# A change to a kernel

A Trainium2 kernel in raw Bass. Each change is traced through the code before it is run; then its result is given, and at the end why.

## The kernel

This version passes the check below. Parts that the changes do not touch are left out, as marked.

~~~python
from contextlib import ExitStack
import concourse.bass as bass
from concourse import mybir
F32 = mybir.dt.float32
F32R = mybir.dt.float32r
U32 = mybir.dt.uint32
I32 = mybir.dt.int32
ACT = mybir.ActivationFunctionType
ALU = mybir.AluOpType
AX = mybir.AxisListType
P = 128
B, T, D = 2, 2048, 256
KD = D // P
TS = 512
NS = T // TS
NJ = TS // P
# ... lines 17 to 20 left out
E0, NE = 14, 16
IN0, SH0, IN1 = 176, 352, 96
NB, NB1 = 80, 48
HM, PH, NST = 48, 64, 128
DI = HM * PH
NCT = DI // P
NR = 4
MLP_W = 2 * KD * P + D
MP_IN, MP_OUT = 2 * KD * P, D
MP_VEC = MP_IN + MP_OUT
MP_CS = MP_VEC + 8
MP_ST = MP_CS + 4
# ... lines 33 to 43 left out
def mm3(pe, out, w, x, first=True, last=True):
# ... lines 45 to 48 left out
class Phase:
# ... lines 50 to 55 left out
    def clear(self):
        first = self.pool[0].num
# ... lines 58 to 62 left out
def rsqrt(act, ph, out, x, eps, name):
    act.activation(out, x, ACT.Ln, bias=eps).then_inc(ph[name + "_ln"], 1)
    need(act, ph, **{name + "_ln": 1})
    act.activation(out, out, ACT.Exp, scale=-0.5).then_inc(ph[name], 1)
def program(nc, xT, table, gla_w, gla_wo, wbc, moe0, ffn0, moe1, mamba, a_dram, outT):
    ctx = ExitStack()
    with ctx:
        pool = [ctx.enter_context(nc.semaphore(f"sig{i}")) for i in range(118)]
        assert [s.num for s in pool] == list(range(pool[0].num, pool[0].num + len(pool)))
        def sb(name, shape, dt=F32, where=ctx):
            return where.enter_context(nc.sbuf_tensor(name, shape, dt))
        bank = ctx.enter_context(nc.psum_tensor("bank", [P, 8, TS], F32))
        tab = sb("tab", [P, TABLE_W])
        def col(name):
            a, b = _cols[name]
            return tab[:, a:b]
# ... lines 79 to 89 stand in the diff
        wo_dram = nc.dram_tensor("ssm_wo_scaled", (NCT, P, MP_OUT), F32, kind="Internal").ap()
        a_drams = (a_dram, nc.dram_tensor("a_scratch1", (HM, T), F32, kind="Internal").ap())
        ea_drams = tuple(nc.dram_tensor(f"ea_scratch{b}", (HM, T), F32, kind="Internal").ap() for b in range(B))
        dec_dram = nc.dram_tensor("dec_scratch", (B * NS * HM * NJ,), F32, kind="Internal").ap()
        f_dram = nc.dram_tensor("f_scratch", (B * NS, 2, P, KD, TS), F32, kind="Internal").ap()
        ffn_dram = nc.dram_tensor("ffn_split", (ffn0.shape[0] + -(-SH0 // P), P, 2 * MLP_W), F32, kind="Internal").ap()
        acc_dram = nc.dram_tensor("acc_scratch", (B, P, KD, T), F32, kind="Internal").ap()
        rows_dram = nc.dram_tensor("rows_scratch", (B * T, D), F32, kind="Internal").ap()
        sorted_dram = nc.dram_tensor("sorted_scratch", (NB * P, D), F32, kind="Internal").ap()
# ... lines 99 to 110 stand in the diff
            ("b_tok", [P, B * T // P, NST]),
            ("c_feat", [P, B * T]),
            ("cb", [P, B * T // P, P]),
            ("a_tok", [P, B * T // P, HM]),
            ("w_tok", [P, B * T // P, HM]))}
        with ExitStack() as own:
            disp1 = {n: sb("disp1_" + n, shape, dt, own) for n, shape, dt in (
                ("place", [P, 2, B * T // P], U32), ("weight", [P, 2, B * T // P], F32), ("expert", [P, B * NB1], I32))}
# ... lines 119 to 126 stand in the diff
    def eg(a):
        return a.rearrange("p (e g) -> p e g", e=E)
# ... lines 129 to 131 left out
    HB = past[0].shape[1]
    blocks, upto_b, first, starts, parts = (count[:, i] for i in range(5))
# ... lines 134 to 142 left out
    dve.tensor_tensor(below, upto, total, ALU.subtract).then_inc(p, 1)
# ... lines 144 to 158 left out
    for i in range(2):
        dve.tensor_reduce(numbers[:, 0, i * HB:(i + 1) * HB].unsqueeze(2), past[i], AX.X, ALU.add).then_inc(p, 1)
    dve.tensor_tensor(ge(pos), ge(ranks), eg(below).rearrange("p e g -> p g e"), ALU.add).then_inc(p, 1)
    dve.tensor_tensor(pick, pick, one, ALU.subtract).then_inc(p, 1)
    made(19)
    dve.tensor_scalar(out["expert"], numbers[:, 0], float(E - 1), 0.0, ALU.min, ALU.add).then_inc(p, 1)
    dve.tensor_tensor(ge(pos), ge(pos), starts.unsqueeze(1).broadcast_to([P, NG, E]), ALU.add).then_inc(p, 1)
# ... lines 166 to 171 left out
    dve.tensor_reduce(found[:, 0].unsqueeze(2), ge(sel), AX.X, ALU.add).then_inc(p, 1)
    dve.tensor_reduce(found[:, 1].unsqueeze(2), ge(total), AX.X, ALU.add).then_inc(p, 1)
    dve.tensor_reduce(out["weight"][:, 0].unsqueeze(2), ge(mask), AX.X, ALU.add).then_inc(p, 1)
    dve.tensor_reduce(out["weight"][:, 1].unsqueeze(2), ge(upto), AX.X, ALU.add).then_inc(p, 1)
# ... lines 176 to 182 stand in the diff
    NX = -(-SH0 // P)
    NT = NF + NX
    NG = G * NJ
    MLP, RF = MLP_W, 3
    with ExitStack() as own:
        def sb(name, shape, dt=F32):
            return own.enter_context(nc.sbuf_tensor("l0_" + name, shape, dt))
# ... lines 190 to 195 left out
        ph = Phase(nc, pool)
# ... lines 197 to 233 left out
        group = h[:].rearrange("p k t -> p (k t)").rearrange("p (r d) -> p r d", d=D)
# ... lines 235 to 249 left out
        ph = Phase(nc, pool)
# ... lines 251 to 253 left out
        def done(eng, name, g, per=1):
            if g >= 0:
                eng.wait_ge(ph[name], (g + 1) * per)
        def has(g):
            return 0 <= g < G
# ... lines 259 to 272 left out
        def split_in(eng, n):
            shared = min(max(0, n + 1 - NF), NX)
# ... lines 275 to 280 stand in the diff
            def _(sp):
                def fetch(n):
# ... lines 283 to 285 left out
                    if n < NF:
                        sp.dma_start(s_raw[:, 0:MLP], ffn0[n]).then_inc(ph["s_raw"], 16)
                    elif n < NT:
                        if len(parts_of(n - NF)) < 8:
                            done(sp, "s_zero", 0)
                        for r, i in enumerate(parts_of(n - NF)):
                            for q in range(2 * KD):
                                sp.dma_start(s_raw[:, q * P + r * 16:q * P + r * 16 + 16],
                                             moe0[i, :, q * P + 8 * E0:(q + 1) * P]).then_inc(ph["s_raw"], 16)
                            sp.dma_start(s_raw[r * 16:r * 16 + 16, 2 * KD * P:MLP],
                                         moe0[i, 8 * E0:P, 2 * KD * P:MLP]).then_inc(ph["s_raw"], 16)
                    else:
                        sp.dma_start(s_raw[:], m_dram[n - NT, :, 0:MP_CS]).then_inc(ph["s_raw"], 16)
                def keep(n):
# ... lines 300 to 302 left out
                    if n < NT:
                        sp.dma_start(ffn_dram[n], s_out[:].bitcast(F32)).then_inc(ph["s_kept"], 16)
                    else:
                        sp.dma_start(wi_dram[n - NT], s_out[:, 0:2 * MP_IN].bitcast(F32)).then_inc(ph["s_kept"], 16)
                        sp.dma_start(wo_dram[n - NT], s_out[:, 2 * MP_IN:2 * MP_IN + MP_OUT].bitcast(F32)).then_inc(ph["s_kept"], 16)
                def clear(a):
# ... lines 309 to 314 stand in the diff
                        split_kept(sp, t)
                    done(sp, "down", n - RF)
                    sp.dma_start(fw[:, n % RF, :].bitcast(F32), ffn_dram[t]).then_inc(ph[f"fw{n % RF}"], 16)
                for k in BEATS:
                    a, c, f = k, k - 1, k - 2
                    fetch(split_of(k, 0))
                    if has(k - 3):
                        bb, ts = at(k - 3)
                        done(sp, "evac", k - 3)
                        sp.dma_start(acc_dram[bb, :, :, ts], base[:, (k - 3) % 3]).then_inc(ph[f"kept{k % 3}"], 16)
# ... lines 325 to 331 left out
                    if has(a + 1) and a >= 0:
                        bb, ts = at(a + 1)
                        done(sp, "base", a)
                        sp.dma_start(x[:], xT[bb, :, :, ts]).then_inc(ph["x"], 16)
# ... lines 336 to 339 left out
                        fetch(split_of(k, 3))
                        keep(split_of(k, 3))
# ... lines 342 to 347 stand in the diff
                            if t == 4:
# ... lines 349 to 352 left out
                bb, ts = at(G - 1)
                done(sp, "evac", G - 1)
                sp.dma_start(acc_dram[bb, :, :, ts], base[:, (G - 1) % 3]).then_inc(ph[f"kept{(G - 1) % 3}"], 16)
# ... lines 356 to 360 left out
            def _(pe):
# ... lines 362 to 484 left out
                def down(f, t):
# ... lines 486 to 786 left out
            def _(dve):
# ... lines 788 to 889 left out
                def place():
                    def flat(t, a, n):
                        return t.rearrange("p k t -> p (k t)")[:, a:a + n]
                    n = NG * E0
                    done(dve, "ranks", 0)
                    done(dve, "var", G - 1)
                    done(dve, "sq", G - 1)
                    done(dve, "mean", G - 1)
                    done(dve, "base", G - 1)
                    done(dve, "xn", G - 1)
                    HB = NB // 2
                    places(dve, ph["placed"], 0, E0, NG, one_all[:], pick_all[:], comb_all[:], bank[:, 4, 0:n], bank[:, 5, 0:n],
                           [flat(t, o, n) for t in (xc[:], sq[:], x[:]) for o in (0, TS)],
                           [flat(t, 0, HB * E0).rearrange("p (b e) -> p b e", e=E0) for t in (xn[:, G % 3], ln[:])],
                           numbers, count, found, 0.0, {"place": disp["place"][:], "weight": disp["weight"][:], "expert": disp["expert"][:]})
# ... lines 905 to 966 left out
                    dve.tensor_tensor(base[:, c % 3], bank[:, 0:2, :], base[:, c % 3], ALU.add).then_inc(ph["acc"], 1)
# ... lines 968 to 981 left out
                for k in BEATS:
# ... lines 983 to 1040 left out
                            second_low(c)
                    if has(f):
# ... lines 1043 to 1049 stand in the diff
    with ExitStack() as own:
        def sb(name, shape, dt=F32, where=own):
            return where.enter_context(nc.sbuf_tensor("ex_" + name, shape, dt))
        gu_hi, gu_lo = sb("gu_hi", [P, E0, KD, GU], F32R), sb("gu_lo", [P, E0, KD, GU], F32R)
        wd_hi, wd_lo = sb("wd_hi", [HH, E0, 2, D], F32R), sb("wd_lo", [HH, E0, 2, D], F32R)
# ... lines 1055 to 1061 stand in the diff
            def tile_of(i, k):
                return raw[:, i % RG, 2 * k * P:2 * (k + 1) * P].rearrange("p (m c) -> p m c", m=2)[:, :, 0:E0 * Q]\
                    .rearrange("p m (e f) -> p m e f", e=E0)
            with nc.Block(no_gpsimd_drain=True) as block:
# ... lines 1066 to 1089 stand in the diff
                        dve.wait_ge(ph["high"], 2 * (i + 1))
# ... lines 1091 to 1100 stand in the diff
            x = sb("x", [P, RX, D], F32, blocks)
            x_hi, x_lo = sb("x_hi", [P, 2, KD, P], F32R, blocks), sb("x_lo", [P, 2, KD, P], F32R, blocks)
            th, h = sb("th", [P, 2, IN0], F32, blocks), sb("h", [P, 2, IN0], F32, blocks)
            h_hi, h_lo = sb("h_hi", [HH, 2, 2, P], F32R, blocks), sb("h_lo", [HH, 2, 2, P], F32R, blocks)
            y = sb("y", [P, RO, D], F32, blocks)
            XT, UG, HT, OUT = 0, 2, 4, 6
            ph = Phase(nc, pool)
            def done(eng, name, n):
                if n >= 0:
                    eng.wait_ge(ph[name], n + 1)
            def has(n):
                return 0 <= n < NB
# ... lines 1113 to 1115 left out
            with nc.Block(no_gpsimd_drain=True) as block:
# ... lines 1117 to 1134 left out
                def _(pe):
# ... lines 1136 to 1160 left out
                    def down(n):
# ... lines 1162 to 1241 left out
def front(nc, pool, bank, wbc, acc_dram, rows_out, sorted_dram, f_dram, a_drams, ea_drams, dec_dram, disp, disp1, swdge,
          st, x_all, col, colk):
    G = B * NS
    NG = NS * NJ
    with ExitStack() as own:
        def sb(name, shape, dt=F32):
            return own.enter_context(nc.sbuf_tensor("fr_" + name, shape, dt))
# ... lines 1249 to 1251 left out
        ph = Phase(nc, pool)
        with nc.sbuf_tensor("fr_bc_raw", [P, KD, D], F32) as w_raw, nc.Block(no_gpsimd_drain=True) as block:
# ... lines 1254 to 1271 left out
        RA = 3
        acc = sb("acc", [P, RA, KD, TS])
# ... lines 1274 to 1287 left out
        ph = Phase(nc, pool)
        def done(eng, name, g, per=1):
            if g >= 0:
                eng.wait_ge(ph[name], (g + 1) * per)
        def has(g):
            return 0 <= g < G
# ... lines 1294 to 1305 left out
        with nc.Block(no_gpsimd_drain=True) as block:
# ... lines 1307 to 1539 left out
            def _(dve):
                for k in BEATS:
# ... lines 1542 to 1604 left out
                    if has(c):
# ... lines 1606 to 1615 left out
                        dve.tensor_tensor(dt, lnu, d, ALU.add).then_inc(ph["sp"], 1)
# ... lines 1617 to 1635 left out
                        dve.tensor_tensor(rest.rearrange("p (j t) -> p j t", j=NJ),
                                          a3[:, :, P - 1:P].broadcast_to([HM, NJ, P]), a3, ALU.subtract).then_inc(ph["rest"], 1)
                        done(dve, "cb_ps", c)
                        dve.tensor_tensor(st["cb"][:, js, :], bank[:, 4, :].rearrange("p (j t) -> p j t", j=NJ),
                                          col("causal128").unsqueeze(1).broadcast_to([P, NJ, P]), ALU.mult).then_inc(ph["cb"], 1)
                    bb = routed(k + 1)
                    if bb is not None:
                        done(dve, "ranks", bb)
                        js = slice(bb * NG, (bb + 1) * NG)
                        spare = ring[:].rearrange("p a j c d -> p (a j c d)") if bb else \
                            x_all[:, (NS + 1) * NJ:, :].rearrange("p j d -> p (j d)")
                        n, m = NG * NE, NB1 // 2 * NE
                        places(dve, ph["place"], bb * PLACE_OPS, NE, NG, one_all[:, js, :], pick_all[:, js, :], comb_all[:, js, :],
                               bank[:, 7, 0:NG * NE], bank[:, 7, NG * NE:2 * NG * NE], [spare[:, i * n:(i + 1) * n] for i in range(6)],
                               [spare[:, 6 * n + i * m:6 * n + (i + 1) * m].rearrange("p (b e) -> p b e", e=NE) for i in range(2)], numbers, count, found, float(bb * NB1 * P),
# ... lines 1651 to 1657 stand in the diff
    N = B * NB1
    NG = NS * NJ
    with ExitStack() as own:
        def sb(name, shape, dt=F32, where=own):
            return where.enter_context(nc.sbuf_tensor("ey_" + name, shape, dt))
        gu_hi, gu_lo = sb("gu_hi", [P, NE, KD, GU], F32R), sb("gu_lo", [P, NE, KD, GU], F32R)
        wd_hi, wd_lo = sb("wd_hi", [HH, NE, D], F32R), sb("wd_lo", [HH, NE, D], F32R)
        RG = 4
        with ExitStack() as setup:
            raw = sb("raw", [P, RG, 2 * KD * P], F32, setup)
            wd_all = sb("wd_all", [P, NE, D], F32, setup)
            wd_raw = wd_all[0:HH]
            more = wd_all[:].rearrange("p e d -> p (e d)").rearrange("p (i w) -> p i w", i=NI - RG)
# ... lines 1671 to 1676 stand in the diff
                return place(i)[:, 2 * k * P:2 * (k + 1) * P].rearrange("p (m e f) -> p m e f", m=2, e=NE)
# ... lines 1678 to 1703 stand in the diff
            ph.clear()
        RX, RO = 4, 3
        x = sb("x", [P, RX, D])
        x_hi, x_lo = sb("x_hi", [P, 2, KD, P], F32R), sb("x_lo", [P, 2, KD, P], F32R)
        th, h = sb("th", [P, 2, HH]), sb("h", [P, 2, HH])
        h_hi, h_lo = sb("h_hi", [HH, 2, P], F32R), sb("h_lo", [HH, 2, P], F32R)
        y = sb("y", [P, RO, D])
        acc = sb("acc", [P, 2, KD, TS])
        ring = x_all[:, 0:4 * NJ, :].rearrange("p (a j c) d -> p a j c d", a=2, c=2)
        z = x_all[:, 4 * NJ:5 * NJ, :]
        IN, UG, HT, OUT, SUM = 0, 2, 4, 5, 6
        ph = Phase(nc, pool)
        def done(eng, name, n, per=1):
            if n >= 0:
                eng.wait_ge(ph[name], (n + 1) * per)
        def has(n):
            return 0 <= n < N
# ... lines 1721 to 1726 left out
        def sent(eng, b):
# ... lines 1728 to 1732 left out
        with nc.Block(no_gpsimd_drain=True) as block:
            @block.sync
            def _(sp):
                def fetch(g):
                    bb, ts = at(g)
# ... lines 1738 to 1740 left out
                def keep(g):
                    bb, ts = at(g)
# ... lines 1743 to 1769 left out
            def _(pe):
# ... lines 1771 to 1793 left out
                def down(n):
# ... lines 1795 to 1828 left out
            def _(act):
# ... lines 1830 to 1847 left out
                def first(g):
# ... lines 1849 to 1915 left out
                def add(g):
                    dve.wait_ge(ph[f"acc{g % 2}"], (g // 2 + 1) * 16)
                    done(dve, "turned", g)
                    dve.tensor_tensor(acc[:, g % 2], bank[:, SUM:SUM + KD, :], acc[:, g % 2], ALU.add).then_inc(ph["sum"], 1)
# ... lines 1920 to 1934 left out
def router_tiles(sb, tag):
    t = {n: sb(tag + n, [P, NJ, NE]) for n in ("lg", "sh", "ex", "pr", "bi", "pick", "one")}
    t["gate"] = sb(tag + "gate", [P, NJ, E0])
    t["m"] = sb(tag + "m", [P, NJ, 4])
    t["top"] = sb(tag + "top", [P, NJ, 8])
# ... lines 1940 to 1946 stand in the diff
        b_tok, c_feat, cb, a_tok, w_tok = (st[n] for n in ("b_tok", "c_feat", "cb", "a_tok", "w_tok"))
        G = B * NS
        N, R, HALF = G * NCT, 3, NCT // 2
# ... lines 1950 to 1952 left out
        ea = sb("ea", [P, R, TS])
# ... lines 1954 to 1961 stand in the diff
        xs = sb("xs", [P, 2, TS])
# ... lines 1963 to 1965 left out
        t1, t2 = sb("t1", [P, TS]), sb("t2", [P, 2, TS])
# ... lines 1967 to 1973 stand in the diff
        ph = Phase(nc, pool)
        def done(eng, name, g, per=1):
            if g >= 0:
                eng.wait_ge(ph[name], (g + 1) * per)
        def landed(eng, name, g, per=16):
            eng.wait_ge(ph[f"{name}{g % R}"], (g // R + 1) * per)
        def has(g):
            return 0 <= g < N
# ... lines 1982 to 1988 left out
        LAST = NCT - 1
        with nc.Block(no_gpsimd_drain=True) as block:
            @block.sync
            def _(sp):
                def weights_in(g):
                    done(sp, "zp", g - R)
                    sp.dma_start(wi[:, g % R, :].bitcast(F32), wi_dram[g % NCT]).then_inc(ph[f"wi{g % R}"], 16)
                def log_decay(g):
                    done(sp, "arg", g - R)
                    t, s = g % NCT, g // NCT
                    sp.dma_start(a_wide[:, g % R], a_drams[s // NS][2 * t:2 * t + 2, step(s)].partition_broadcast(P))\
                        .then_inc(ph[f"wide{g % R}"], 16)
                def since_start(g):
                    done(sp, "t1", g - R)
                    t, s = g % NCT, g // NCT
                    for h in range(2):
                        src = ea_drams[s // NS][2 * t + h:2 * t + h + 1, step(s)].rearrange("o t -> (o t)")
                        sp.dma_start(ea[h * PH:(h + 1) * PH, g % R], src.partition_broadcast(PH)).then_inc(ph[f"ea{g % R}"], 16)
                def weights_out(g):
                    done(sp, "out", g - R)
                    sp.dma_start(wo[:, g % R, :], wo_dram[g % NCT]).then_inc(ph[f"wo{g % R}"], 16)
                def inputs(s):
                    done(sp, "zp", (s - 1) * NCT - 1)
                    for i in range(2):
                        sp.dma_start(f[:, s % 2, i].bitcast(F32), f_dram[s, i]).then_inc(ph[f"f{s % 2}"], 16)
                def decays(s):
                    done(sp, "state", (s - 1) * NCT - 1, NJ)
                    sp.dma_start(dec[:, s % 2], dec_dram[s * HM * NJ:(s + 1) * HM * NJ].partition_broadcast(P))                        .then_inc(ph[f"dec{s % 2}"], 16)
                def sums(s):
# ... lines 2018 to 2036 stand in the diff
                    if has(k + 1):
                        since_start(k + 1)
# ... lines 2039 to 2053 left out
            def _(pe):
# ... lines 2055 to 2110 left out
                for k in BEATS:
# ... lines 2112 to 2120 left out
                    if k - 2 in (0, NS * NCT):
                        pe.wait_ge(ph["init"], 16 * (k // (NS * NCT) + 1))
# ... lines 2123 to 2132 left out
            def _(act):
                def convolve(g):
                    s, t = g // NCT, g % NCT
                    done(act, "xp", g)
                    act.wait_ge(ph["edge"], 2 * s + (t >= HALF) + 1)
# ... lines 2138 to 2144 stand in the diff
                    done(act, "zs", g - 1)
                    act.activation(tz[:], bank[:, Z, :], ACT.Tanh, scale=0.5).then_inc(ph["tz"], 1)
                def differences(g, h):
# ... lines 2148 to 2151 left out
                    for j in range(NJ):
                        i = act.activation(mt[:, h, chunk(j)], a_wide[:, g % R, h, chunk(j)], ACT.Relu,
                                           bias=a_tok[:, s * NJ + j, 2 * t + h:2 * t + h + 1], scale=-1.0)
                    if h:
                        i.then_inc(ph["arg"], 1)
                def tanh(g):
                    done(act, "tap", g, NR)
                    done(act, "x_tok", g - 1)
                    act.activation(bank[:, XT, :], cv[:], ACT.Tanh).then_inc(ph["th"], 1)
# ... lines 2161 to 2198 left out
            def _(pl):
# ... lines 2200 to 2205 left out
                def to_end(g):
# ... lines 2207 to 2209 left out
                    pl.tensor_tensor(xd[:].rearrange("p j (h c) -> p j h c", h=2),
                                     x_tok[:].rearrange("p j (h c) -> p j h c", h=2),
                                     w_tok[:, s * NJ:(s + 1) * NJ, 2 * t:2 * t + 2].unsqueeze(3)
                                     .broadcast_to([P, NJ, 2, PH]), ALU.mult).then_inc(ph["xd"], 1)
# ... lines 2214 to 2223 left out
                def squares(g):
# ... lines 2225 to 2227 left out
                    if t == 0:
                        done(pl, "yms", s - 1)
# ... lines 2230 to 2235 stand in the diff
                        to_end(k - 1)
# ... lines 2237 to 2266 stand in the diff
                        a = NR - 1 - k
                        dve.scalar_tensor_tensor(cv[:, a:TS], bank[:, X, 0:TS - a], taps[:, t, k:k + 1], cv[:, a:TS],
                                                 ALU.mult, ALU.add).then_inc(ph["tap"], 1)
# ... lines 2270 to 2273 left out
                def silu(g):
                    done(dve, "th", g)
                    done(dve, "t2", g - 2)
                    dve.scalar_tensor_tensor(xs[:, g % 2], bank[:, XT, :], 1.0, cv[:], ALU.add, ALU.mult).then_inc(ph["xs"], 1)
                def scan(g):
                    s, t = g // NCT, g % NCT
                    done(dve, "u", g)
                    if t == 0:
                        dve.wait_ge(ph[f"dec{s % 2}"], (s // 2 + 1) * 16)
# ... lines 2283 to 2290 stand in the diff
                        after = part[:, g % 2, j, :] if j < NJ - 1 else chain[:, (s + 1) % 2, t, :]
                        if j == NJ - 1 and s % NS == NS - 1:
                            dve.sem_inc(ph["state"], 1)
                            break
                        for h in range(2):
                            hs = slice(h * PH, (h + 1) * PH)
# ... lines 2297 to 2300 left out
                def own_tokens(g):
                    done(dve, "intra", g)
                    done(dve, "y", g - 2)
                    dve.scalar_tensor_tensor(t2[:, g % 2], xs[:, g % 2], vec[:, g % NCT, 5:6], bank[:, INTRA, :],
# ... lines 2305 to 2308 left out
                    done(dve, "y", g - 1)
                    dve.tensor_tensor(t1[:], bank[:, INTER, :], ea[:, g % R], ALU.mult).then_inc(ph["t1"], 1)
# ... lines 2311 to 2326 stand in the diff
                        evacuate(e // NCT)
                    if has(k):
# ... lines 2329 to 2346 stand in the diff
    import concourse.bacc as bacc
    from concourse.bass_utils import run_bass_kernel_spmd as run
# ... lines 2349 to 2354 left out
    def put(name, a):
# ... lines 2356 to 2379 left out
    put("gnorm", np.tile(w["L0_attn_gnorm_w"], P // HV)[:, None])
# ... lines 2381 to 2401 left out
    arrays["ffn0"] = hidden_tiles(padded(w["L0_attn_w_gate"].T), padded(w["L0_attn_w_up"].T), padded(w["L0_attn_w_down"]))
    parts = []
    for routed, shared, down in (("wg", "sg", False), ("wu", "su", False), ("wd", "sd", True)):
# ... lines 2405 to 2408 left out
    arrays["moe0"] = hidden_tiles(*parts)
    arrays["moe1"] = hidden_tiles(by_expert(w["L1_ffn_gate_w"].transpose(0, 2, 1)),
                                  by_expert(w["L1_ffn_up_w"].transpose(0, 2, 1)), by_expert(w["L1_ffn_down_w"]))
    zx = win[:2 * DI].reshape(2, NCT, P, KD, P).transpose(1, 4, 3, 0, 2).reshape(NCT, P, -1)
    vec = np.zeros((NCT, P, 8), np.float32)
# ... lines 2414 to 2419 left out
    init = w["L1_attn_ssm_state"].reshape(NCT, 2, NST, PH).transpose(0, 2, 1, 3).reshape(NCT, P, P)
# ... lines 2421 to 2424 left out
    a_dram = nc.dram_tensor("a_scratch", (HM, T), F32, kind="Internal").ap()
    out = nc.dram_tensor("out_dram", (B, P, KD, T), F32, kind="ExternalOutput").ap()
# ... lines 2427 to 2430 left out
~~~

## The check

Each version is built for the chip and then run in the instruction-level simulator with its race detector on. The run must end, and the outputs must be finite and agree with the reference within bounds. A version can fail by a data race, a semaphore race, a deadlock, NaN or inf, wrong values, a read of memory that it has not written, or a refusal by the build. The simulator fills memory that was never written with NaN and refuses most reads of bytes that still belong to an earlier tile.

## Change 1, to the kernel above

~~~diff
--- before.py
+++ after.py
@@ -79,11 +79,18 @@
         def colk(name, k=KD):
             return col(name).rearrange("p (k c) -> p k c", k=k)
         ident = col("ident")
+        swdge = {n: ctx.enter_context(nc.semaphore(n)) for n in
+                 [f"group{r}" for r in range(4)] + [f"put{r}" for r in range(4)] + [f"{n}{a}{j}" for n in ("in", "back") for a in range(2) for j in range(NJ)] + ["vec", "ordered"] +
+                 [f"sent{b}{r}" for b in range(B) for r in range(4)]}
+        down_drams = (nc.dram_tensor("down0_scratch", (2, IN0 // 2, E0, D), F32, kind="Internal").ap(),
+                      nc.dram_tensor("down1_scratch", (IN1, NE, D), F32, kind="Internal").ap())
+        vec_dram = nc.dram_tensor("vec_scratch", (P, NCT, 12), F32, kind="Internal").ap()
         with nc.Block(no_gpsimd_drain=True) as block:
             ph = Phase(nc, pool)
             @block.sync
             def _(sp):
                 sp.dma_start(tab[:], table).then_inc(ph["table"], 16)
+                sp.dma_start(vec_dram, mamba[:, :, MP_VEC:MP_ST].rearrange("t p c -> p t c")).then_inc(swdge["vec"], 16)
                 sp.wait_ge(ph["table"], 16)
         ph.clear()
         wi_dram = nc.dram_tensor("ssm_wi_split", (NCT, P, 2 * MP_IN), F32, kind="Internal").ap()
@@ -99,12 +106,9 @@
         out_dram = nc.dram_tensor("expert_scratch", (NB * P, D), F32, kind="Internal").ap()
         disp = {n: sb("disp_" + n, shape, dt) for n, shape, dt in (
             ("place", [P, 2, B * T // P], U32), ("weight", [P, 2, B * T // P], F32), ("expert", [P, NB], I32))}
-        swdge = {n: ctx.enter_context(nc.semaphore(n)) for n in
-                 [f"group{r}" for r in range(4)] + [f"put{r}" for r in range(4)] + [f"{n}{a}{j}" for n in ("in", "back") for a in range(2) for j in range(NJ)] +
-                 [f"sent{b}{r}" for b in range(B) for r in range(4)]}
-        layer0(nc, pool, bank, xT, gla_w, gla_wo, ffn0, mamba, ffn_dram, wi_dram, wo_dram, acc_dram, moe0, rows_dram,
+        layer0(nc, pool, bank, xT, gla_w, gla_wo, ffn0, mamba, ffn_dram, wi_dram, wo_dram, acc_dram, moe0, moe1, down_drams, rows_dram,
                sorted_dram, disp, swdge, col, colk)
-        experts(nc, pool, bank, moe0, sorted_dram, out_dram, disp, col)
+        experts(nc, pool, bank, moe0, down_drams[0], sorted_dram, out_dram, disp, swdge, col)
         sorted1_dram = nc.dram_tensor("sorted1_scratch", (B * NB1 * P, D), F32, kind="Internal").ap()
         out1_dram = nc.dram_tensor("expert1_scratch", (B * NB1 * P, D), F32, kind="Internal").ap()
         st = {n: sb(n, shape) for n, shape in (
@@ -119,8 +123,8 @@
             x_all = sb("x_all", [P, B * T // P, D], F32, own)
             front(nc, pool, bank, wbc, acc_dram, out_dram, sorted1_dram, f_dram, a_drams, ea_drams, dec_dram, disp, disp1, swdge,
                   st, x_all, col, colk)
-            experts1(nc, pool, bank, moe1, sorted1_dram, out1_dram, acc_dram, disp1, swdge, x_all, col)
-        ssm(nc, pool, bank, mamba, wi_dram, wo_dram, a_drams, ea_drams, dec_dram, acc_dram, f_dram, outT, st, col)
+            experts1(nc, pool, bank, moe1, down_drams[1], sorted1_dram, out1_dram, acc_dram, disp1, swdge, x_all, col)
+        ssm(nc, pool, bank, mamba, wi_dram, wo_dram, a_drams, ea_drams, dec_dram, acc_dram, f_dram, outT, st, vec_dram, swdge, col)
 def places(dve, p, n0, E, NG, one, pick, comb, ranks, sums, tmp, past, numbers, count, found, base, out):
     def made(n):
         dve.wait_ge(p, n0 + n)
@@ -176,7 +180,7 @@
     made(27)
     dve.tensor_copy(out["place"], found[:]).then_inc(p, 1)
 PLACE_OPS = 30
-def layer0(nc, pool, bank, xT, gla_w, gla_wo, ffn0, m_dram, ffn_dram, wi_dram, wo_dram, acc_dram, moe0, rows_dram,
+def layer0(nc, pool, bank, xT, gla_w, gla_wo, ffn0, m_dram, ffn_dram, wi_dram, wo_dram, acc_dram, moe0, moe1, down_drams, rows_dram,
            sorted_dram, disp, swdge, col, colk):
     G = B * NS
     NF = ffn0.shape[0]
@@ -275,6 +279,7 @@
             eng.wait_ge(ph["s_raw"], 16 * (n + 1 - shared) + 16 * sum(5 * len(parts_of(i)) for i in range(shared)))
         def parts_of(i):
             return range(8 * i, min(8 * i + 8, SH0 // 16))
+        N_DOWN0, N_DOWN1 = moe0.shape[0], moe1.shape[0]
         BEATS = range(-1, G + 2)
         with nc.Block(no_gpsimd_drain=True) as block:
             @block.sync
@@ -309,6 +314,15 @@
                     n = sorted_dram.shape[0] // G
                     rows = sorted_dram[a * n:(a + 1) * n].rearrange("(p r) d -> p r d", p=P)
                     sp.dma_start(rows, zeros[:].unsqueeze(1).broadcast_to([P, n // P, D])).then_inc(ph["cleared"], 16)
+                def order_down(n):
+                    if n < N_DOWN0:
+                        h, r = n // (N_DOWN0 // 2), n % (N_DOWN0 // 2) * 8
+                        sp.dma_start(down_drams[0][h, r:r + 8], moe0[n, 0:E0 * 8, 2 * KD * P:MLP].rearrange("(e f) d -> f e d", e=E0))\
+                            .then_inc(swdge["ordered"], 16)
+                    elif n < N_DOWN0 + N_DOWN1:
+                        i = n - N_DOWN0
+                        sp.dma_start(down_drams[1][i * 8:(i + 1) * 8], moe1[i, :, 2 * KD * P:MLP].rearrange("(e f) d -> f e d", e=NE))\
+                            .then_inc(swdge["ordered"], 16)
                 def hidden_weights(f, t):
                     n = f * NT + t
                     if f == 0:
@@ -342,6 +356,8 @@
                     else:
                         for t in range(NT):
                             hidden_weights(f, t)
+                            if t in (3, 5, 6, 7, 9):
+                                order_down(f * 5 + (3, 5, 6, 7, 9).index(t))
                             if t == 2:
                                 keep(split_of(k, 1))
                                 fetch(split_of(k, 2))
@@ -1043,7 +1059,7 @@
                         done(dve, "down", f * NT + NT - 1)
                         dve.tensor_tensor(base[:, f % 3], bank[:, 6:8, :], base[:, f % 3], ALU.add).then_inc(ph["evac"], 1)
         ph.clear()
-def experts(nc, pool, bank, moe0, sorted_dram, out_dram, disp, col):
+def experts(nc, pool, bank, moe0, down_dram, sorted_dram, out_dram, disp, swdge, col):
     NI = moe0.shape[0]
     GU, HH, Q = 2 * IN0, IN0 // 2, 8
     NI2 = NI // 2
@@ -1055,7 +1071,7 @@
         RG = 12
         with ExitStack() as setup:
             raw = sb("raw", [P, RG, 2 * KD * P], F32, setup)
-            wd_raw = sb("wd_raw", [HH, E0, 2, D], F32, setup)
+            wd_raw = sb("wd_raw", [HH, 2, E0, D], F32, setup)
             ph = Phase(nc, pool)
             def columns(w, i, k):
                 return w[:, :, k, :].rearrange("p e (m f) -> p m e f", m=2)[:, :, :, i * Q:(i + 1) * Q]
@@ -1066,24 +1082,24 @@
                 @block.sync
                 def _(sp):
                     for i in range(NI):
-                        r = i % NI2 * Q
-                        sp.dma_start(wd_raw[r:r + Q, :, i // NI2, :],
-                                     moe0[i, 0:E0 * Q, 2 * KD * P:MLP_W].rearrange("(e f) d -> f e d", e=E0))\
-                            .then_inc(ph[f"down{i // NI2}"], 16)
-                    for i in range(NI):
                         if i >= RG:
                             sp.wait_ge(ph["low"], 2 * (i - RG + 1))
                         sp.dma_start(raw[:, i % RG, :], moe0[i, :, 0:2 * KD * P]).then_inc(ph[f"raw{i % RG}"], 16)
+                        if i == 3:
+                            sp.wait_ge(swdge["ordered"], NI * 16)
+                        if i in (3, 6):
+                            h = i // 6
+                            sp.dma_start(wd_raw[:, h], down_dram[h]).then_inc(ph[f"down{h}"], 16)
                 @block.scalar
                 def _(act):
                     for i in range(NI):
                         act.wait_ge(ph[f"raw{i % RG}"], (i // RG + 1) * 16)
                         for k in range(KD):
                             act.activation(columns(gu_hi, i, k), tile_of(i, k), ACT.Copy).then_inc(ph["high"], 1)
-                        if i in (2, 5):
-                            h = i // 3
-                            act.wait_ge(ph[f"down{h}"], NI2 * 16)
-                            act.activation(wd_hi[:, :, h, :], wd_raw[:, :, h, :], ACT.Copy).then_inc(ph["down_high"], 1)
+                        if i in (4, 8):
+                            h = i // 8
+                            act.wait_ge(ph[f"down{h}"], 16)
+                            act.activation(wd_hi[:, :, h, :], wd_raw[:, h], ACT.Copy).then_inc(ph["down_high"], 1)
                 @block.vector
                 def _(dve):
                     for i in range(NI):
@@ -1091,10 +1107,10 @@
                         for k in range(KD):
                             dve.tensor_tensor(columns(gu_lo, i, k), tile_of(i, k), columns(gu_hi, i, k).bitcast(F32), ALU.subtract)\
                                 .then_inc(ph["low"], 1)
-                        if i in (2, 5):
-                            h = i // 3
+                        if i in (4, 8):
+                            h = i // 8
                             dve.wait_ge(ph["down_high"], h + 1)
-                            dve.tensor_tensor(wd_lo[:, :, h, :], wd_raw[:, :, h, :], wd_hi[:, :, h, :].bitcast(F32), ALU.subtract)
+                            dve.tensor_tensor(wd_lo[:, :, h, :], wd_raw[:, h], wd_hi[:, :, h, :].bitcast(F32), ALU.subtract)
             ph.clear()
         with ExitStack() as blocks:
             RX, RO = 4, 3
@@ -1651,7 +1667,7 @@
                                {"place": disp1["place"][:, :, js], "weight": disp1["weight"][:, :, js],
                                 "expert": disp1["expert"][:, bb * NB1:(bb + 1) * NB1]})
         ph.clear()
-def experts1(nc, pool, bank, moe1, sorted_dram, rows_out, acc_dram, disp1, swdge, x_all, col):
+def experts1(nc, pool, bank, moe1, down_dram, sorted_dram, rows_out, acc_dram, disp1, swdge, x_all, col):
     G = B * NS
     NI = moe1.shape[0]
     GU, HH, Q = 2 * IN1, IN1, 8
@@ -1671,6 +1687,9 @@
             ph = Phase(nc, pool)
             def columns(w, i, k):
                 return w[:, :, k, :].rearrange("p e (m f) -> p m e f", m=2)[:, :, :, i * Q:(i + 1) * Q]
+            ORDERED = (down_dram.shape[0] // Q + 2 * IN0 // 2 // Q) * 16
+            def half(h):
+                return slice(h * NE // 2, (h + 1) * NE // 2)
             def place(i):
                 return raw[:, i, :] if i < RG else more[:, i - RG, :]
             def tile_of(i, k):
@@ -1678,26 +1697,33 @@
             with nc.Block(no_gpsimd_drain=True) as block:
                 @block.sync
                 def _(sp):
-                    for i in range(NI):
-                        sp.dma_start(wd_raw[i * Q:(i + 1) * Q],
-                                     moe1[i, :, 2 * KD * P:MLP_W].rearrange("(e f) d -> f e d", e=NE)).then_inc(ph["down"], 16)
-                    for i in range(NI):
-                        if i == RG:
-                            sp.wait_ge(ph["down_low"], 1)
+                    sp.wait_ge(swdge["ordered"], ORDERED)
+                    for h in range(2):
+                        sp.dma_start(wd_raw[:, half(h)], down_dram[:, half(h)]).then_inc(ph[f"down{h}"], 16)
+                        for i in range(h * RG // 2, (h + 1) * RG // 2):
+                            sp.dma_start(place(i), moe1[i, :, 0:2 * KD * P]).then_inc(ph[f"raw{i}"], 16)
+                    for i in range(RG, NI):
+                        if (i - RG) % 4 == 0:
+                            sp.wait_ge(ph["down_low"], (i - RG) // 4 + 1)
                         sp.dma_start(place(i), moe1[i, :, 0:2 * KD * P]).then_inc(ph[f"raw{i}"], 16)
                 @block.scalar
                 def _(act):
-                    act.wait_ge(ph["down"], NI * 16)
-                    act.activation(wd_hi[:], wd_raw, ACT.Copy).then_inc(ph["down_high"], 1)
                     for i in range(NI):
+                        if i in (0, RG // 2):
+                            h = i // (RG // 2)
+                            act.wait_ge(ph[f"down{h}"], 16)
+                            act.activation(wd_hi[:, half(h)], wd_raw[:, half(h)], ACT.Copy).then_inc(ph["down_high"], 1)
                         act.wait_ge(ph[f"raw{i}"], 16)
                         for k in range(KD):
                             act.activation(columns(gu_hi, i, k), tile_of(i, k), ACT.Copy).then_inc(ph["high"], 1)
                 @block.vector
                 def _(dve):
-                    dve.wait_ge(ph["down_high"], 1)
-                    dve.tensor_tensor(wd_lo[:], wd_raw, wd_hi[:].bitcast(F32), ALU.subtract).then_inc(ph["down_low"], 1)
                     for i in range(NI):
+                        if i in (0, RG // 2):
+                            h = i // (RG // 2)
+                            dve.wait_ge(ph["down_high"], h + 1)
+                            dve.tensor_tensor(wd_lo[:, half(h)], wd_raw[:, half(h)], wd_hi[:, half(h)].bitcast(F32), ALU.subtract)\
+                                .then_inc(ph["down_low"], 1)
                         dve.wait_ge(ph["high"], 2 * (i + 1))
                         for k in range(KD):
                             dve.tensor_tensor(columns(gu_lo, i, k), tile_of(i, k), columns(gu_hi, i, k).bitcast(F32), ALU.subtract)
@@ -1940,7 +1966,7 @@
     t["idx"] = sb(tag + "idx", [P, NJ, 8], U32)
     t["idf"] = sb(tag + "idf", [P, NJ, 8])
     return t
-def ssm(nc, pool, bank, m_dram, wi_dram, wo_dram, a_drams, ea_drams, dec_dram, acc_dram, f_dram, outT, st, col):
+def ssm(nc, pool, bank, m_dram, wi_dram, wo_dram, a_drams, ea_drams, dec_dram, acc_dram, f_dram, outT, st, vec_dram, swdge, col):
     with ExitStack() as own:
         def sb(name, shape, dt=F32):
             return own.enter_context(nc.sbuf_tensor(name, shape, dt))
@@ -1954,8 +1980,8 @@
         dec = sb("dec", [P, 2, HM * NJ])
         vec = sb("vec", [P, NCT, 12])
         taps = sb("taps", [P, NCT, 5])
-        halo, edge = sb("halo", [P, NCT, 3]), sb("edge", [P, NCT, 3])
-        edge1, edge2 = sb("edge1", [P, NCT, 2]), sb("edge2", [P, NCT, 1])
+        halo, first = sb("halo", [P, NCT, 3]), sb("first", [P, NCT, 3])
+        first1, first2 = sb("first1", [P, NCT, 2]), sb("first2", [P, NCT, 1])
         chain = sb("chain", [P, 2, NCT, P])
         part = sb("part", [P, 2, NJ - 1, P])
         cv, tz = sb("cv", [P, TS]), sb("tz", [P, TS])
@@ -1967,7 +1993,6 @@
         y, ys = sb("y", [P, TS]), sb("ys", [P, TS])
         yz = sb("yz", [P, 2, TS])
         y2, yr = sb("y2", [P, TS]), sb("yr", [P, TS])
-        proj = sb("proj", [P, KD, TS])
         f = sb("f", [P, 2, 2, KD, TS], F32R)
         acc = sb("acc", [P, KD, TS])
         X, Z, XT, INTRA, INTER, UPD, OUT = 1, 0, 2, 3, 4, 5, 6
@@ -2018,19 +2043,23 @@
                     done(sp, "kept", s - 1, 16)
                     sp.dma_start(acc[:], acc_dram[s // NS, :, :, step(s)]).then_inc(ph["acc"], 16)
                 def keep(s):
-                    done(sp, "sum", s)
+                    done(sp, "evac", s)
                     sp.dma_start(outT[s // NS, :, :, step(s)], acc[:]).then_inc(ph["kept"], 16)
                 def start():
                     done(sp, "state", (NS - 1) * NCT - 1, NJ)
                     done(sp, "inter", (NS - 1) * NCT - 1)
                     sp.dma_start(chain[:, 0], m_dram[:, :, MP_ST:MP_W].rearrange("t p c -> p t c")).then_inc(ph["init"], 16)
+                sp.wait_ge(swdge["vec"], 16)
+                sp.dma_start(vec[:], vec_dram).then_inc(ph["vec"], 16)
                 inputs(0)
                 weights_in(0)
-                sp.dma_start(vec[:], m_dram[:, :, MP_VEC:MP_ST].rearrange("t p c -> p t c")).then_inc(ph["vec"], 16)
                 log_decay(0)
+                weights_in(1)
+                log_decay(1)
+                since_start(0)
                 decays(0)
                 sp.dma_start(chain[:, 0], m_dram[:, :, MP_ST:MP_W].rearrange("t p c -> p t c")).then_inc(ph["init"], 16)
-                for k in range(-1, N + 1):
+                for k in range(0, N + 1):
                     if has(k + 2):
                         weights_in(k + 2)
                         log_decay(k + 2)
@@ -2138,7 +2167,7 @@
                     if s < G - 1:
                         act.activation(halo[:, t, :], bank[:, X, TS - 3:TS], ACT.Copy).then_inc(ph["halo"], 1)
                     done(act, "xs", g - 1)
-                    act.activation(cv[:], bank[:, X, :], ACT.Identity, bias=taps[:, t, 4:5], scale=taps[:, t, 3:4])\
+                    act.activation(cv[:, 3:TS], bank[:, X, 3:TS], ACT.Identity, bias=taps[:, t, 4:5], scale=taps[:, t, 3:4])\
                         .then_inc(ph["c0"], 1)
                 def gate(g):
                     done(act, "zp", g)
@@ -2230,6 +2259,30 @@
                         pl.tensor_copy(y2[:], ys[:]).then_inc(ph["y2"], 1)
                     else:
                         pl.tensor_tensor(y2[:], y2[:], ys[:], ALU.add).then_inc(ph["y2"], 1)
+                def edge(s, half, i):
+                    ts = slice(half * HALF, (half + 1) * HALF)
+                    n = 6 * (2 * s + half)
+                    src = halo[:, ts, :] if s % NS else vec[:, ts, 8:11]
+                    def tap(k, width):
+                        return taps[:, ts, k:k + 1].broadcast_to([P, HALF, width])
+                    if i == 0 and s % NS:
+                        done(pl, "halo", (s - 1) * NCT + half * HALF + HALF - 1)
+                    if i < 3:
+                        o = (first, first1, first2)[i]
+                        pl.tensor_tensor(o[:, ts, :], src[:, :, i:3], tap(i, 3 - i), ALU.mult).then_inc(ph["edge_op"], 1)
+                    else:
+                        pl.wait_ge(ph["edge_op"], n + i)
+                    if i == 3:
+                        pl.tensor_tensor(first[:, ts, 0:2], first[:, ts, 0:2], first1[:, ts, :], ALU.add).then_inc(ph["edge_op"], 1)
+                    if i == 4:
+                        pl.tensor_tensor(first[:, ts, 0:1], first[:, ts, 0:1], first2[:, ts, :], ALU.add).then_inc(ph["edge_op"], 1)
+                    if i == 5:
+                        pl.tensor_tensor(first[:, ts, :], first[:, ts, :], tap(4, 3), ALU.add).then_inc(ph["edge_op"], 1)
+                        pl.wait_ge(ph["edge_op"], n + 6)
+                        pl.sem_inc(ph["edge"], 1)
+                pl.wait_ge(ph["taps"], 1)
+                for i in range(12):
+                    edge(0, i // 6, i % 6)
                 for k in BEATS:
                     if has(k - 1):
                         decayed(k - 1)
@@ -2237,30 +2290,19 @@
                     if has(k - 3):
                         outputs(k - 3)
                         squares(k - 3)
+                    s, t = k // NCT, k % NCT
+                    if 0 <= t - HALF - 1 < 6 and s + 1 < G:
+                        edge(s + 1, 0, t - HALF - 1)
+                    if 0 <= t - 1 < 6 and 0 < s < G:
+                        edge(s, 1, t - 1)
             @block.vector
             def _(dve):
-                def edges(s, half):
-                    ts = slice(half * HALF, (half + 1) * HALF)
-                    n = 5 * (2 * s + half)
-                    src = halo[:, ts, :] if s % NS else vec[:, ts, 8:11]
-                    if s % NS:
-                        done(dve, "halo", (s - 1) * NCT + half * HALF + HALF - 1)
-                    def tap(k, width):
-                        return taps[:, ts, k:k + 1].broadcast_to([P, HALF, width])
-                    dve.tensor_tensor(edge[:, ts, :], src, tap(0, 3), ALU.mult).then_inc(ph["edge_op"], 1)
-                    dve.tensor_tensor(edge1[:, ts, :], src[:, :, 1:3], tap(1, 2), ALU.mult).then_inc(ph["edge_op"], 1)
-                    dve.tensor_tensor(edge2[:, ts, :], src[:, :, 2:3], tap(2, 1), ALU.mult).then_inc(ph["edge_op"], 1)
-                    dve.wait_ge(ph["edge_op"], n + 3)
-                    dve.tensor_tensor(edge[:, ts, 0:2], edge[:, ts, 0:2], edge1[:, ts, :], ALU.add).then_inc(ph["edge_op"], 1)
-                    dve.wait_ge(ph["edge_op"], n + 4)
-                    i = dve.tensor_tensor(edge[:, ts, 0:1], edge[:, ts, 0:1], edge2[:, ts, :], ALU.add)
-                    i.then_inc(ph["edge_op"], 1)
-                    dve.wait_ge(ph["edge_op"], n + 5)
-                    dve.sem_inc(ph["edge"], 1)
                 def convolve(g):
-                    t = g % NCT
+                    s, t = g // NCT, g % NCT
                     done(dve, "c0", g)
-                    dve.tensor_tensor(cv[:, 0:3], cv[:, 0:3], edge[:, t, :], ALU.add).then_inc(ph["tap"], 1)
+                    dve.wait_ge(ph["edge"], 2 * s + (t >= HALF) + 1)
+                    dve.scalar_tensor_tensor(cv[:, 0:3], bank[:, X, 0:3], taps[:, t, 3:4], first[:, t, :],
+                                             ALU.mult, ALU.add).then_inc(ph["tap"], 1)
                     for k in range(NR - 1):
                         if k:
                             dve.wait_ge(ph["tap"], g * NR + k + 1)
@@ -2283,8 +2325,8 @@
                     done(dve, "inter", g - 2)
                     if g >= NCT:
                         done(dve, "state", g - NCT, NJ)
-                    if g == NS * NCT:
-                        dve.wait_ge(ph["init"], 32)
+                    if g in (0, NS * NCT):
+                        dve.wait_ge(ph["init"], 16 * (g // (NS * NCT) + 1))
                     for j in range(NJ):
                         if j:
                             dve.wait_ge(ph["state"], g * NJ + j)
@@ -2311,16 +2353,12 @@
                 def evacuate(s):
                     done(dve, "out", s * NCT + LAST)
                     done(dve, "yr", s)
-                    dve.tensor_tensor(proj[:], bank[:, OUT:OUT + KD, :], yr[:].unsqueeze(1).broadcast_to([P, KD, TS]), ALU.mult)\
-                        .then_inc(ph["evac"], 1)
-                def add(s):
-                    done(dve, "evac", s)
+                    o = bank[:, OUT:OUT + KD, :]
+                    dve.tensor_tensor(o, o, yr[:].unsqueeze(1).broadcast_to([P, KD, TS]), ALU.mult).then_inc(ph["scaled"], 1)
+                    done(dve, "scaled", s)
                     done(dve, "acc", s, 16)
-                    dve.tensor_tensor(acc[:], acc[:], proj[:], ALU.add).then_inc(ph["sum"], 1)
+                    dve.tensor_tensor(acc[:], o, acc[:], ALU.add).then_inc(ph["evac"], 1)
                 dve.wait_ge(ph["taps"], 1)
-                edges(0, 0)
-                edges(0, 1)
-                dve.wait_ge(ph["init"], 16)
                 for k in BEATS:
                     e = k - 5
                     if has(e) and e % NCT == LAST:
@@ -2329,18 +2367,11 @@
                         convolve(k)
                         gate(k)
                         silu(k)
-                    s, t = k // NCT, k % NCT
-                    if t == HALF + 1 and s + 1 < G:
-                        edges(s + 1, 0)
-                    if t == 1 and 0 < s < G:
-                        edges(s, 1)
                     if has(k - 1):
                         scan(k - 1)
                         own_tokens(k - 1)
                     if has(k - 2):
                         state_part(k - 2)
-                    if has(e) and e % NCT == LAST:
-                        add(e // NCT)
         ph.clear()
 def kernel(**inputs):
     import numpy as np
~~~

### Trace

1. The diff in order.
 - `program`: `swdge` moves up and gains `vec` and `ordered`. `down_drams` and `vec_dram` are new, and a DRAM-to-DRAM copy into `vec_dram` joins the first block.
 - Calls and signatures: `moe1`, `down_drams`, `vec_dram`, `swdge` are passed on.
 - `layer0`: `order_down` issues DRAM-to-DRAM copies, all incrementing `swdge["ordered"]`.
 - `experts`: `wd_raw` becomes `[HH, 2, E0, D]` and is loaded by two DMAs from `down_drams[0]` after a wait on `ordered`.
 - `experts1`: down weights load in two expert halves, with slots of `more` reused half by half.
 - `ssm`: `vec` comes from `vec_dram`; edge arithmetic moves from VectorE to GpSimd, into `first`, `first1`, `first2`; `cv[:, 0:3]` is formed by VectorE alone; `proj` goes and the scaled product stays in PSUM; the `init` wait moves into `scan`; the SP prologue is unrolled.

2. Semaphore count. `pool` has 118. `swdge` has 4+4+16+2+8 = 34. The total of 152 is under the 256 of a NeuronCore, of which some are reserved. `vec` and `ordered` are outside `pool`, so the `ph.clear()` calls do not reach them.

3. `vec_dram`. Its one DMA increments `vec` by 16; `sp.wait_ge(swdge["vec"], 16)` stands directly before `sp.dma_start(vec[:], vec_dram)`. Shapes: 24 tiles, 128 partitions, columns `MP_VEC:MP_ST` = 8+4 = 12. One producer and a full-count wait close this.

4. `order_down` indices. IN0 = 176 and two halves of 88 rows at 8 rows per tile give 22 tiles, confirmed by `NI2 = NI // 2` with `r = i % NI2 * Q` in the old load. IN1 = 96 gives 12. For n = 0: h = 0, rows 0:8. For n = 10: rows 80:88. For n = 11: h = 1, r = 0. For n = 21: h = 1, rows 80:88. The source is 112 rows by columns 512:768, viewed as 8 x 14 x 256, matching the destination. For n = 22..33 the source is 128 rows viewed as 8 x 16 x 256, and rows 0:96 are filled. The calls use `f * 5 + index`: f = 0..6 covers 0..34, with 34 meeting neither branch. NF's value is left out, so whether t = 9 exists rests on an unprinted input shape.

5. Which increments can meet `sp.wait_ge(swdge["ordered"], NI * 16)` in `experts`? NI is `moe0.shape[0]` = 22, so the wait is for 352. By then SP has issued all 34 copies in `layer0`: n = 21 at f = 4, n = 33 at f = 6. All increment the same semaphore, to a final 544. So 12 copies, worth 192, that the wait does not mean to count may already be in flight or finished.

6. Does anything order the first 22 before the last 12? They share the SP issuing engine. The Trainium skill, in DMA: Bandwidth & Descriptors, says completion is not FIFO per issuing engine and that two DMAs in flight sharing a semaphore can let an early count pass through the later one's partial increments. No DMA on `ordered` is followed by a wait before the next is issued. The unchanged lines of `layer0` cannot name `ordered`, since it did not exist. `hidden_weights` waits on `down` and split counts, which belong to other work. In addition, the copies' k is small: the slowest dimension is 8 on the source side, so on HWDGE the other 16 − 8 units arrive at once for every copy. Thus 34 issued copies give at least 34·8 = 272 without any data landing, and 80 more units from any of them reach 352. The count does not identify the first 22 copies.

7. Does a block boundary settle it? The first block issues the `vec` copy and waits only for `table` before ending; `vec` is then awaited much later, in `ssm`. The code itself treats a DMA as outstanding across blocks. No printed line makes the block end wait for the `ordered` copies. Consequently that wait does not by itself order `sp.dma_start(wd_raw[:, h], down_dram[h])` after its producers.

8. Contrast within the old text: it kept `down0` and `down1` separate, each waited at its full `NI2 * 16`. The new form is a partial count on a shared semaphore. The later wait is `ORDERED = (12 + 22) * 16 = 544`, the entire count, so `experts1` is sound here.

9. Remainder of `experts`. SP issues half 0 after i = 3 and half 1 after i = 6 (`i // 6` gives 0, 1). ScalarE converts at i = 4 and 8; VectorE subtracts after `down_high` of 1 and 2. `raw` slots do not wrap until i = 12, so no cycle arises.

10. `experts1`. `more` slot size is 16·256/8 = 512 columns, two experts each. Tiles 4..7 cover experts 0..7, tiles 8..11 experts 8..15. At i = 4 SP waits for `down_low` 1, at i = 8 for 2. The half being overwritten has been read by ScalarE (`down_high`) and VectorE (`down_low`). Both conversions happen at i = 0 and 2, ahead of any tile that needs them. Closed.

11. `edge` on GpSimd. Each half does 6 operations, n = 0, 6, 12, and waits n+3, n+4, n+5, n+6, matching the increments. Operands are in SBUF. `first` halves for s+1 are rewritten from t = 13 (HALF = 12); `to_end(k - 1)` reads `x_tok` for tile 12, produced downstream of VectorE's `silu(12)`, which follows the last read of the first half. Its waits are left out, but that data dependency is the existing one. ScalarE's retained `edge` wait keeps `halo` from being overwritten early. `edge(s+1, 0, 5)` falls at t = 18, before it is needed.

12. `evacuate`. Each VectorE instruction has one PSUM input and one SBUF input, and the fp32 write to PSUM is permitted. `scaled` separates the two, and `evac` now increments only after the last PSUM read. `keep` waits for `evac`, so `acc` is complete. The `init` wait moved into `scan` has values 16 and 32 at g = 0 and 96, each before the first state use.

13. Weighing. The addresses and the other new chains close. The wait for 352 on a semaphore that 34 outstanding copies raise to 544 does not: later copies can satisfy it. It is met at the start of `experts`. A semaphore race is forecast, with some doubt over how the checker orders DMAs of one queue.

Verdict before the run: it fails with a semaphore race (chance of passing: 24 in 100).

### Result

The version failed with a semaphore race.

~~~text
SemaphoreRace: SP (I-7914) waits for semaphore $243 ordered >= 352, which can be met by SP (I-305) (incremented it to 16), SP (I-317) (incremented it to 32), SP (I-321) (incremented it to 48), SP (I-325) (incremented it to 64), SP (I-359) (incremented it to 80), SP (I-369) (incremented it to 96), SP (I-372) (incremented it to 112), SP (I-375) (incremented it to 128), SP (I-408) (incremented it to 144), SP (I-418) (incremented it to 160), SP (I-421) (incremented it to 176), SP (I-424) (incremented it to 192), SP (I-457) (incremented it to 208), SP (I-467) (incremented it to 224), SP (I-470) (incremented it to 240), SP (I-473) (incremented it to 256), SP (I-506) (incremented it to 272), SP (I-516) (incremented it to 288), SP (I-519) (incremented it to 304), SP (I-522) (incremented it to 320), SP (I-553) (incremented it to 336), SP (I-563) (incremented it to 352) and also by SP (I-372) (inc
~~~

## Trying a fix

Step 6 found it: the wait of I-7914 for 352 on `ordered` can count later copies. The list also shows four increments per frame (I-359, I-369, I-372, I-375, then I-408), so `t = 9` likely never occurs. Separate semaphores and existing beats are needed. The message is cut.

~~~diff
--- before.py
+++ after.py
@@ -81,5 +81,5 @@
         ident = col("ident")
         swdge = {n: ctx.enter_context(nc.semaphore(n)) for n in
-                 [f"group{r}" for r in range(4)] + [f"put{r}" for r in range(4)] + [f"{n}{a}{j}" for n in ("in", "back") for a in range(2) for j in range(NJ)] + ["vec", "ordered"] +
+                 [f"group{r}" for r in range(4)] + [f"put{r}" for r in range(4)] + [f"{n}{a}{j}" for n in ("in", "back") for a in range(2) for j in range(NJ)] + ["vec", "ordered0", "ordered1"] +
                  [f"sent{b}{r}" for b in range(B) for r in range(4)]}
         down_drams = (nc.dram_tensor("down0_scratch", (2, IN0 // 2, E0, D), F32, kind="Internal").ap(),
@@ -319,9 +319,9 @@
                         h, r = n // (N_DOWN0 // 2), n % (N_DOWN0 // 2) * 8
                         sp.dma_start(down_drams[0][h, r:r + 8], moe0[n, 0:E0 * 8, 2 * KD * P:MLP].rearrange("(e f) d -> f e d", e=E0))\
-                            .then_inc(swdge["ordered"], 16)
+                            .then_inc(swdge["ordered0"], 16)
                     elif n < N_DOWN0 + N_DOWN1:
                         i = n - N_DOWN0
                         sp.dma_start(down_drams[1][i * 8:(i + 1) * 8], moe1[i, :, 2 * KD * P:MLP].rearrange("(e f) d -> f e d", e=NE))\
-                            .then_inc(swdge["ordered"], 16)
+                            .then_inc(swdge["ordered1"], 16)
                 def hidden_weights(f, t):
                     n = f * NT + t
@@ -357,6 +357,6 @@
                         for t in range(NT):
                             hidden_weights(f, t)
-                            if t in (3, 5, 6, 7, 9):
-                                order_down(f * 5 + (3, 5, 6, 7, 9).index(t))
+                            if t in (3, 4, 5, 6, 7):
+                                order_down(f * 5 + (3, 4, 5, 6, 7).index(t))
                             if t == 2:
                                 keep(split_of(k, 1))
@@ -1087,5 +1087,5 @@
                         sp.dma_start(raw[:, i % RG, :], moe0[i, :, 0:2 * KD * P]).then_inc(ph[f"raw{i % RG}"], 16)
                         if i == 3:
-                            sp.wait_ge(swdge["ordered"], NI * 16)
+                            sp.wait_ge(swdge["ordered0"], NI * 16)
                         if i in (3, 6):
                             h = i // 6
@@ -1688,5 +1688,5 @@
             def columns(w, i, k):
                 return w[:, :, k, :].rearrange("p e (m f) -> p m e f", m=2)[:, :, :, i * Q:(i + 1) * Q]
-            ORDERED = (down_dram.shape[0] // Q + 2 * IN0 // 2 // Q) * 16
+            ORDERED = down_dram.shape[0] // Q * 16
             def half(h):
                 return slice(h * NE // 2, (h + 1) * NE // 2)
@@ -1698,5 +1698,5 @@
                 @block.sync
                 def _(sp):
-                    sp.wait_ge(swdge["ordered"], ORDERED)
+                    sp.wait_ge(swdge["ordered1"], ORDERED)
                     for h in range(2):
                         sp.dma_start(wd_raw[:, half(h)], down_dram[:, half(h)]).then_inc(ph[f"down{h}"], 16)
~~~

`ordered0` totals 22 * 16 = 352 and `ordered1` 12 * 16 = 192, each awaited in full, with 153 semaphores. Without `t = 9`, n = 4, 9, 14, 19 would be skipped and `ordered0` would end at 288, a deadlock the race hid. Beats 3 to 7 supply all 34 copies if f = 6 takes the printed branch. The left-out waits around `edge` and the shortened prologue in `ssm` are the remaining risk. Chance of passing: 80 in 100.

The patched version passed the check.

The run confirms the pair: separate semaphores and `(3, 4, 5, 6, 7)` make all 34 copies happen, so `f` = 6 takes the printed branch; it was not run on a chip. Neither half was tested alone, so the deadlock, which rests on a left-out `NT`, stays likely, not shown. The patch cures the fault, keeps every overlap the change sought, costs one semaphore, and leaves no other printed place to mend.

## Why change 1 failed

The rule that decides the race: when DMAs share one semaphore, a wait for a count of their increments is sound only if increments outside that count are ordered after the wait, or after the increments that it counted. Copies into `down_drams[1]` had neither order against the wait in `experts`. The Trainium skill, in DMA: Bandwidth & Descriptors, agrees that completion is not FIFO per issuing engine. Before the change the loads of each half in `experts`, and all the down loads in `experts1`, had a semaphore of their own in their own phase, awaited in full.

The second fault, likely: an issue slot picked by a loop index outside the range issues nothing. Without `t` = 9, 28 copies are issued: 18 into `down_drams[0]` (288) and 10 into `down_drams[1]` (160), 448 in all. The wait for 352 then needs at least four of the latter, and `ORDERED` = 544 is never reached.

A chip would be harmed: on the inferred count six blocks stay unwritten, four of them in `down_drams[0]`.

The trace in hindsight. The forecast of a semaphore race was right. Steps 5 and 6 decided it, by the shared semaphore. The skipped copies were missed; what follows on them rests on `t` = 9 lying outside `range(NT)`, which the ids make likely.

Step 4: the calls do not cover "0..34"; the ids give four copies per `f`, and `n` = 4, 9, 14, 19, 24, 29 are left out. Its doubt about `t` = 9 was well placed.

Step 5: "all 34 copies" and "final 544" are 28 and 448; "12 copies, worth 192" is 10, worth 160.

Step 6: "34·8 = 272" is 28·8 = 224, so 128 more are needed, not 80.

Step 8: "the entire count, so `experts1` is sound here" fails: 544 exceeds 448, so SP would hang there (not run). The patched version waits for 192 on `ordered1`, which its 12 copies reach.

Step 13: "34 outstanding copies raise to 544" is again 28 and 448. "The addresses and the other new chains close" fails on the same count: six blocks are never copied, and the wait for 544 cannot be met.

To carry over. When DMAs share one semaphore, check for each wait that every increment it does not count is ordered after the wait or after the increments that it counts; and when issue slots are picked by a tuple of loop indices, check that every index lies inside the loop's range.
